# A change to a kernel

A Trainium2 kernel in raw Bass. Each change is traced through the code before it is run; then its result is given, and at the end why.

## The inputs

The reference program's inputs, by name, type and shape:

~~~text
x: float32 [8, 1024, 128]
adj: int32 [1024, 1024]
L0_gnn_Wq: float32 [128, 128]
L0_gnn_bq: float32 [128]
L0_gnn_Wk: float32 [128, 128]
L0_gnn_bk: float32 [128]
L0_gnn_Wv: float32 [128, 128]
L0_gnn_bv: float32 [128]
L0_gnn_Wo: float32 [128, 128]
L0_gnn_bo: float32 [128]
L0_gnn_gamma: float32 [128]
L0_gnn_beta: float32 [128]
L0_ffn_gate_w: float32 [128, 8]
L0_ffn_gate_b: float32 [8]
L0_ffn_W1: float32 [8, 128, 256]
L0_ffn_b1: float32 [8, 256]
L0_ffn_W2: float32 [8, 256, 128]
L0_ffn_b2: float32 [8, 128]
~~~

## The kernel

This version passes the check below. Parts that the changes do not touch are left out, as marked.

~~~python
from contextlib import ExitStack
import concourse.bass as bass
from concourse import mybir
ALU = mybir.AluOpType
ACT = mybir.ActivationFunctionType
AX = mybir.AxisListType
F32 = mybir.dt.float32
F16 = mybir.dt.float16
BF16 = mybir.dt.bfloat16
I32 = mybir.dt.int32
U32 = mybir.dt.uint32
P = 128
WSCALE = 256.0
QKSCALE = 64.0
EPS = 1e-5
LIMIT = 10.0
RSQRT_MAGIC = float(0x5F3759DF - 0x400000)
NEWTON = 3
STAT_STEPS = 7 + 3 * NEWTON
def gnn_moe(nc, x, adj, Wq, bq, Wk, bk, Wv, bv, Wo, bo, gamma, beta, gate_w, gate_b, W1, b1, W2, b2, out):
    NB, N, D = x.shape
    T = N // P
    HEADS, DH = 4, 32
    E, _, HID = W1.shape
    KH = HID // P
    HALF = N // 2
    TH = T // 2
    STEPS = 2 * T
# ... lines 29 to 35 stand in the diff
    QSCALE = float(DH) ** -0.5
    SCORE = QKSCALE * QKSCALE
    ctx = ExitStack()
    with ctx:
        def sb(name, shape, dt):
            return ctx.enter_context(nc.sbuf_tensor(name, shape, dt))
        def sem(name):
            return ctx.enter_context(nc.semaphore(name))
        ident = sb("ident", [P, P], F32)
        identb = sb("identb", [P, P], BF16)
        expert_no = sb("expert_no", [P, E], F32)
        vec = sb("vec", [P, E * KH + 3], F32)
        qk_bias = sb("qk_bias", [P, 2], F32)
        bo_parts = sb("bo_parts", [1, 2, P], F16)
        bo_sum = sb("bo_sum", [1, P], F32)
        ones_row = sb("ones_row", [1, P], F16)
        bv_total = sb("bv_total", [P, 1], F32)
        wqkv_hi = sb("wqkv_hi", [P, 3, P], F16)
        wqkv_lo = sb("wqkv_lo", [P, 3, P], F16)
        woT = sb("woT", [P, P], F32)
        rows_bc = sb("rows_bc", [P, 3, P], F32)
        gate_b_bc = sb("gate_b_bc", [P, E], F32)
# ... lines 58 to 74 stand in the diff
        qk_hi = sb("qk_hi", [P, 4, HALF], F16)
        qk_lo = sb("qk_lo", [P, 4, HALF], F16)
        qstack = sb("qstack", [P, 2, HEADS, N], F16)
        kstack = sb("kstack", [P, 2, HEADS, N], F16)
        v_sb = sb("v_sb", [P, 2, T, P], F32)
        gather = sb("gather", [P, 2, GROUP, DH], F32)
        prob_ring = sb("prob_ring", [P, 4 * HEADS * HALF], F32)
        probs = prob_ring[:, :].rearrange("p (r h n) -> p r h n", r=4, h=HEADS)
        clip_buf = prob_ring[:, 0:2 * HEADS * HALF]
# ... lines 84 to 90 stand in the diff
        res = sb("res", [P, 2, TH, P], F32)
        wqkvo_raw = res[:, 0, :, :]
        stats = sb("stats", [P, 4 * T, 6], F32)
        mean, shift, msq, var_e, rstd = [
            sb(name, [P, NB * T], F32) for name in ("mean", "shift", "msq", "var_e", "rstd")]
        shift2 = sb("shift2", [P, 2, TH], F32)
        stats2 = sb("stats2", [P, TH, 6], F32)
# ... lines 98 to 104 stand in the diff
        def from_limit(first, *dims):
            size = 1
            for d in dims:
                size *= d
            flat = limit[:, :, :].rearrange("p t n -> p (t n)").bitcast(F32)[:, first:first + size]
            return flat.rearrange("p (a b) -> p a b", b=dims[-1]) if len(dims) == 2 else flat
        TILES = NB * T
        SPANS = (slice(0, TILES - T), slice(TILES - T, TILES))
        mean_b, msq_b, var_b, rstd_b, shift_b = mean, msq, var_e, rstd, shift
        gsum = from_limit(0, TILES)
        stats_b = from_limit(TILES * (3 + 6 * E), TILES, 6)
        logit, top, top_at, gprob, pick0, pick1 = [from_limit(TILES * (1 + E * i), TILES, E) for i in range(6)]
        top_at = top_at.bitcast(U32)
        top_no = from_limit(TILES * (1 + 6 * E), TILES, 2)
        x2T_hi = qstack[:, :, :, :].rearrange("p a h n -> p (a h n)").rearrange("p (c n) -> p c n", n=HALF)
        x2T_lo = kstack[:, :, :, :].rearrange("p a h n -> p (a h n)").rearrange("p (c n) -> p c n", n=HALF)
        cw_flat = xn[:, 2, 0:TH, :].rearrange("p t d -> p (t d)")
        cw_all = cw_flat.rearrange("p (t e) -> p t e", e=E)
        cw_chunks = cw_flat.rearrange("p (c t e) -> p c t e", t=TH, e=E)
        xn2 = xn[:, 0, :, :].rearrange("p (r t) d -> p r t d", t=TH)
        cw = sb("cw", [P, 2, TH, E], F32)
        cw_s = sb("cw_s", [P, 2, TH, E], F32)
        cwT = rspread[0:E, 0, :]
        score_ps = ctx.enter_context(nc.psum_tensor("score_ps", [P, 4, HALF], F32))
        sum_ps = ctx.enter_context(nc.psum_tensor("sum_ps", [P, 2, HALF], F32))
        side_ps = ctx.enter_context(nc.psum_tensor("side_ps", [P, 2, HALF], F32))
        den_ps = side_ps[:, 1, 0:HALF // 2]
        logits_ps = score_ps[:, 0, :].rearrange("p (c n) -> p c n", n=TH * E)
        qk_dram = nc.dram_tensor("qk_dram", (4, P, N), F16, kind="Internal").ap()
        den_dram = nc.dram_tensor("den_dram", (2, P, HALF // 2), F32, kind="Internal").ap()
        def side(i):
            return side_ps[:, i, :]
        def side_tiles(i):
            return side_ps[:, i, :].rearrange("p (t d) -> p t d", t=TH)
        consts_ready = sem("consts_ready")
        w_loaded = sem("w_loaded")
        rows_loaded = sem("rows_loaded")
        adj_loaded = [sem(f"adj_loaded{t}") for t in range(T)]
        ffn_w_loaded = sem("ffn_w_loaded")
        w_turned = sem("w_turned")
        w_split = sem("w_split")
# ... lines 146 to 149 left out
        ffn_step = sem("ffn_step")
# ... lines 151 to 170 left out
        ctx_done = sem("ctx_done")
        den_added = sem("den_added")
        ctx_copied = sem("ctx_copied")
        rinv_ready = sem("rinv_ready")
        rinv_stored = sem("rinv_stored")
        rspread_loaded = [sem(f"rspread_loaded{j}") for j in range(GROUP)]
        scaled_ready = sem("scaled_ready")
        chunk_added = sem("chunk_added")
# ... lines 179 to 211 left out
        LAST = NB - 1
        CONSTS = 3 + E + 2 * GROUP + 2
        CHUNKS = 2 * NB
        MIDDLE = NB // 2
        GATE_OPS = 11
        BATCHES = (range(0, 1), range(1, NB - 4), range(NB - 4, NB))
        def wait(eng, s, value):
            if not isinstance(value, int) or value > 0:
                eng.wait_ge(s, value)
        def bodies(eng, body):
            body(0)
            with eng.Fori(0, (NB - 2) // 2) as i:
                body(2 * i + 1, 1)
                body(2 * i + 2, 0)
            body(LAST)
        def batches(body):
            for b in range(NB):
                body(b)
        out_v = out.rearrange("b (c t p) d -> b c p t d", c=2, t=TH)
        def from_all(v, b, t):
            return v.rearrange("p (b t) -> p b t", t=T)[:, b, t:t + 1]
        def x1_tiles(b):
            return x1[:, b, :].rearrange("p (t d) -> p t d", t=T)
        block = ctx.enter_context(nc.Block())
        @block.sync
        def _(sp):
            def load_x(i):
                first, end = BATCHES[i].start, BATCHES[i].stop
                sp.dma_start(x1[:, first:end, :].rearrange("p b (t d) -> p (b t) d", d=D),
                             x[first:end].rearrange("b (t p) d -> p (b t) d", p=P)).then_inc(x_loaded[i], 16)
            load_x(0)
            for i, w in enumerate((Wq, Wk, Wv, Wo)):
                sp.dma_start(wqkvo_raw[:, i, :], w).then_inc(w_loaded, 16)
            sp.dma_start(vec_raw[0:E * KH, :], b1.rearrange("e (k p) -> (e k) p", p=P)).then_inc(w_loaded, 16)
            for i, v in enumerate((bq, bk, bv)):
                sp.dma_start(vec_raw[E * KH + i:E * KH + i + 1, :], v.rearrange("(o d) -> o d", o=1)).then_inc(w_loaded, 16)
            load_x(1)
            adj_v = adj.rearrange("(t p) k -> p t k", t=T)
            for t in range(T):
                sp.dma_start(adj_raw[t], adj_v[:, t, :]).then_inc(adj_loaded[t], 16)
            for i, v in enumerate((bo, gamma, beta)):
                sp.dma_start(rows_bc[:, i, :], v.partition_broadcast(P)).then_inc(rows_loaded, 16)
            sp.dma_start(gate_b_bc[:], gate_b.partition_broadcast(P)).then_inc(rows_loaded, 16)
# ... lines 255 to 290 stand in the diff
            with sp.Fori(0, NB) as b:
                store(b, 0)
                store(b, 1)
            sp.wait_ge(stored[0], 16 * NB)
            sp.wait_ge(stored[1], 16 * NB)
        @block.gpsimd
        def _(pool):
            pool.memset(ident[:], 0.0).then_inc(consts_ready, 1)
            pool.memset(identb[:], 0.0).then_inc(consts_ready, 1)
            pool.memset(gather[:], 0.0).then_inc(consts_ready, 1)
            pool.memset(shift2[:], 0.0).then_inc(x1_ready, 1)
            pool.memset(neg_half[:], -0.5).then_inc(rstd2_ready, 1)
            pool.memset(ones_row[:], 1.0).then_inc(bo_step, 1)
            for e in range(E):
                pool.memset(expert_no[:, e:e + 1], float(e)).then_inc(consts_ready, 1)
            pool.wait_ge(consts_ready, 3)
            for c in range(2):
                for j in range(GROUP):
                    pool.memset(gather[:, c, j, 2 * j + c:DH:2 * GROUP], 1.0).then_inc(consts_ready, 1)
            for m in (ident, identb):
                pool.affine_select(out=m[:], in_=m[:], compare_op=ALU.not_equal, fill=1.0, base=0,
                                   pattern=[[-1, P]], channel_multiplier=1).then_inc(consts_ready, 1)
            def add_beta(bb):
                pool.wait_ge(xn_ready, 2 * bb + 2)
                pool.tensor_tensor(x1_tiles(bb), x1_tiles(bb), rows_bc[:, 2:3, :].to_broadcast([P, T, P]),
                                   ALU.add).then_inc(x_beta_ready, 1)
            def normalise(b, s):
# ... lines 318 to 325 stand in the diff
                else:
                    pool.wait_ge(chunk_added, g)
                    pool.tensor_tensor(fresh, fresh, by, ALU.mult).then_inc(scaled_ready, 1)
                    pool.wait_ge(scaled_ready, (T - 1) * n + k)
                    if k == T - 1:
                        wait(pool, wo_done, n - 1)
                    pool.tensor_tensor(ctxT[:, half, :] if k == T - 1 else ctx_acc[:], ctx_acc[:], fresh,
                                       ALU.add).then_inc(chunk_added, 1)
            def post_root(n):
                pool.wait_ge(moments2_ready, n + 1)
                wait(pool, y_ready, n - 1)
                pool.tensor_scalar(rstd2[:, n % 2, :], moments2[:, n % 2, :, 1], EPS, 1.0, ALU.add,
                                   ALU.mult).then_inc(rstd2_ready, 1)
                pool.tensor_scalar(shift2[:, n % 2, :], moments2[:, n % 2, :, 0], -1.0, 1.0, ALU.mult, ALU.mult)
                pool.wait_ge(rstd2_ready, 2 * n + 2)
                pool.tensor_tensor(rstd2[:, n % 2, :], rstd2[:, n % 2, :], neg_half[:], ALU.pow).then_inc(rstd2_ready, 1)
                pool.wait_ge(rstd2_ready, 2 * n + 3)
                pool.tensor_tensor(shift2[:, n % 2, :], shift2[:, n % 2, :], rstd2[:, n % 2, :],
                                   ALU.mult).then_inc(shift2_ready, 1)
            def post_final(b, half):
                n = 2 * b + half
                pool.wait_ge(x_beta_ready, b + 1)
                pool.wait_ge(y_ready, n + 1)
                pool.tensor_tensor(res[:, half, :, :], res[:, half, :, :], rows_bc[:, 1:2, :].to_broadcast([P, TH, P]),
                                   ALU.mult).then_inc(y_scaled, 1)
                pool.wait_ge(y_scaled, n + 1)
                x1_half = x1[:, b, half * HALF:half * HALF + HALF].rearrange("p (t d) -> p t d", t=TH)
                pool.tensor_tensor(x1_half, res[:, half, :, :], x1_half, ALU.add).then_inc(x1_ready, 1)
            pool.wait_ge(rows_loaded, 16 * 6)
            add_beta(0)
            pool.tensor_scalar(gate_raw[:], gate_raw[:], WSCALE, 1.0, ALU.mult, ALU.mult).then_inc(gate_step, 1)
            pool.wait_ge(gate_step, 1)
            pool.tensor_scalar(gate_hi[:], gate_raw[:], 1.0, 1.0, ALU.mult, ALU.mult).then_inc(gate_step, 1)
            pool.wait_ge(gate_step, 2)
            pool.tensor_tensor(gate_lo[:], gate_raw[:], gate_hi[:], ALU.subtract).then_inc(gate_step, 1)
            def split_ffn(n, hi, lo):
                pool.wait_ge(ffn_w_loaded, 16 * 2)
                pool.tensor_scalar(w_raw[n], w_raw[n], WSCALE, 1.0, ALU.mult, ALU.mult).then_inc(ffn_step, 1)
                pool.wait_ge(ffn_step, 3 * n + 1)
                pool.tensor_scalar(hi, w_raw[n], 1.0, 1.0, ALU.mult, ALU.mult).then_inc(ffn_step, 1)
                pool.wait_ge(ffn_step, 3 * n + 2)
                pool.tensor_tensor(lo, w_raw[n], hi, ALU.subtract).then_inc(ffn_step, 1)
            def body(b, par=None):
                par = b % 2 if par is None else par
                first, last = isinstance(b, int) and b == 0, isinstance(b, int) and b == LAST
                second = isinstance(b, int) and b == 1
                for s in range(STEPS):
                    if s == 0 and not first and not second:
                        post_root(2 * b - 3)
                    if s == 12 and not first:
                        post_root(2 * b - 2)
                    if s >= LAG:
                        normalise(b, s - LAG)
                    elif not first:
                        normalise(b - 1, s - LAG + STEPS)
                    if s == 5 and not first and not second:
                        post_final(b - 2, 1)
                    if s == 14 and not first:
# ... lines 384 to 395 stand in the diff
                    post_root(2 * LAST - 1)
                if s == STEPS - 4:
                    post_root(2 * LAST)
                normalise(LAST, s)
                if s == STEPS - LAG + 2:
                    post_final(LAST - 1, 1)
                if s == STEPS - 2:
# ... lines 403 to 408 stand in the diff
                    pool.tensor_tensor(hid_lo[:, u % 4, k, :], hid[:, u % 4, k, :], hid_hi[:, u % 4, k, :],
                                       ALU.subtract).then_inc(hid_lo_ready, 1)
            def body_b(b, par=None):
                for half in range(2):
                    for u in range(E):
                        hid_low(2 * b + half, u)
            bodies(pool, body_b)
        @block.scalar
        def _(act):
            act.wait_ge(w_turned, 1)
            for i, scale in enumerate((QKSCALE * QSCALE, QKSCALE, WSCALE)):
                ins = act.activation(wqkv_hi[:, i, :], side_tiles(0)[:, i, :], ACT.Copy, scale=scale)
            ins.then_inc(w_split, 1)
            act.activation(woT[:], side_tiles(0)[:, 3, :], ACT.Copy).then_inc(w_split, 1)
            act.wait_ge(w_turned, 2)
            act.activation(vec[:], side(1)[:, 0:E * KH + 3], ACT.Copy).then_inc(w_split, 1)
            act.activation(qk_bias[:, 0:1], side(1)[:, E * KH:E * KH + 1], ACT.Copy, scale=QKSCALE * QSCALE)
            act.activation(qk_bias[:, 1:2], side(1)[:, E * KH + 1:E * KH + 2], ACT.Copy, scale=QKSCALE).then_inc(w_split, 1)
            act.activation(bv_total[:], side(1)[:, E * KH + 2:E * KH + 3], ACT.Copy, scale=float(T)).then_inc(w_split, 1)
            def prep_xn(bb, tiles):
                if tiles[0] == 0:
                    act.wait_ge(shift_ready, min(bb, 2) + 1)
                    wait(act, res_ready, 2 * (bb - 2))
                for t in tiles:
                    ins = act.activation(xn[:, bb % 3, t, :], x1_tiles(bb)[:, t, :], ACT.Identity,
                                         bias=from_all(shift[:, :], bb, t), scale=from_all(rstd[:, :], bb, t))
                    if t % TH == TH - 1:
                        ins.then_inc(xn_ready, 1)
            def post_y(n, tiles):
                if tiles[0] == 0:
                    act.wait_ge(shift2_ready, n + 1)
                for t in tiles:
                    ins = act.activation(res[:, n % 2, t, :], res[:, n % 2, t, :], ACT.Identity,
                                         bias=shift2[:, n % 2, t:t + 1], scale=rstd2[:, n % 2, t:t + 1])
                if tiles[-1] == TH - 1:
                    ins.then_inc(y_ready, 1)
            def xT_high(bb, c, bank=0):
                act.wait_ge(xT_done, 2 * bb + c + 1)
                act.activation(xT_hi[:, c, :], side(bank), ACT.Copy).then_inc(xT_hi_ready, 1)
            def qk_high(bb, i, bank=0):
                act.wait_ge(qk_proj_done, 4 * bb + i + 1)
                wait(act, parts_stored, 64 * (bb - 1) + 32 * (i // 2 + 1))
                act.activation(qk_hi[:, i, :], side(bank), ACT.Identity,
                               bias=qk_bias[:, i // 2:i // 2 + 1]).then_inc(qk_hi_ready, 1)
            def store_parts(bb, i):
                for part, (ready, src) in enumerate(((qk_hi_ready, qk_hi), (qk_lo_ready, qk_lo))):
                    act.wait_ge(ready, 4 * bb + 2 * i + 2)
                    act.dma_start(qk_dram[2 * i + part].rearrange("p (c n) -> p c n", c=2),
                                  src[:, 2 * i:2 * i + 2, :]).then_inc(parts_stored, 16)
            def stack_parts(bb, par, i):
                both = isinstance(bb, int) and bb == 0
                act.wait_ge(parts_stored, 64 * bb + (64 if both else 32 * i + 32))
                dst, order = ((qstack, (0, 0, 1, 1)), (kstack, (0, 1, 0, 1)))[i]
                for r, part in enumerate(order):
                    if r == 0:
                        wait(act, qk_done, 2 * STEPS * (bb - 1))
                    act.dma_start(dst[DH * r:DH * r + DH, par, :, :],
                                  qk_dram[2 * i + part].rearrange("(h d) n -> d h n", h=HEADS)).then_inc(stacked, 16)
            def v_copy(bb, par, c, bank=0):
                act.wait_ge(v_proj_done, 2 * bb + c + 1)
                act.activation(v_sb[:, par, c * TH:c * TH + TH, :], side_tiles(bank), ACT.Copy,
                               scale=1.0 / WSCALE).then_inc(v_ready, 1)
            def ctx_copy(b, s):
# ... lines 472 to 478 stand in the diff
                xT_high(0, c, c)
            for i in range(4):
                qk_high(0, i, i % 2)
            for c in range(2):
                v_copy(0, 0, c, c)
            for i in range(2):
                store_parts(0, i)
            for k in range(T):
                if k == 3:
                    for i in range(2):
                        stack_parts(0, 0, i)
                act.wait_ge(mask_turned, k + 1)
                act.activation(limit[:, k, :], side(k % 2).bitcast(BF16), ACT.Copy,
                               bias=-LIMIT * SCORE).then_inc(limit_ready, 1)
            def exp(b, s, u):
                act.wait_ge(clip_done, 2 * STEPS * b + 2 * s + u + 1)
                act.activation(probs[:, s % 4, 2 * u:2 * u + 2, :], probs[:, s % 4, 2 * u:2 * u + 2, :],
                               ACT.Exp, scale=1.0 / SCORE).then_inc(exp_done, 1)
            def body(b, par=None):
                par = b % 2 if par is None else par
                first, last = isinstance(b, int) and b == 0, isinstance(b, int) and b == LAST
                second = isinstance(b, int) and b == 1
                for s in range(STEPS):
                    exp(b, s, 0)
                    if s > DEPTH:
                        ctx_copy(b, s - DEPTH - 1)
                    elif not first:
                        ctx_copy(b - 1, s - DEPTH - 1 + STEPS)
                    if not last:
                        if s in (2, 3):
                            xT_high(b + 1, s - 2)
                        if s in (4, 5, 6, 7):
                            qk_high(b + 1, s - 4)
                        if s in (10, 11):
                            v_copy(b + 1, 1 - par, s - 10)
                    exp(b, s, 1)
                    if not last:
                        if s in (0, 1):
                            prep_xn(b + 1, range(s * TH, s * TH + TH))
                        if s in (9, 11):
                            stack_parts(b + 1, 1 - par, (s - 9) // 2)
                        if s in (7, 9):
                            store_parts(b + 1, (s - 7) // 2)
                    if s == 3 and not first and not second:
                        post_y(2 * b - 3, range(TH))
                    if s in (12, 13) and not first:
                        post_y(2 * b - 2, (range(0, 2), range(2, TH))[s - 12])
            batches(body)
            for s in range(STEPS - DEPTH - 1, STEPS):
# ... lines 528 to 530 left out
            def xn2_even(b):
                wait(act, x2T_done, 2 * b - 1)
# ... lines 533 to 536 left out
            def x2T_high(b, half):
                c = 2 * b + half
                act.wait_ge(x2T_done, c + 1)
                act.activation(x2T_hi[:, c, :], sum_ps[:, half, :], ACT.Copy).then_inc(x2T_hi_ready, 1)
            def gate_weights(c, half):
                wait(act, acc_done, E * (c - 1))
                act.activation(cw[:, half, :, :], cw_chunks[:, c, :, :], ACT.Copy)
                act.activation(cw_s[:, half, :, :], cw_chunks[:, c, :, :], ACT.Copy,
                               scale=1.0 / WSCALE).then_inc(cw_copied, 1)
            def cwT_copy(c):
                act.wait_ge(cwT_done, c + 1)
                wait(act, b2_done, c)
                act.activation(cwT, side(1)[0:E, :], ACT.Copy).then_inc(cwT_ready, 1)
            def gelu(c, u):
                n = E * c + u
                for k in range(KH):
                    act.wait_ge(z_done, 2 * n + k + 1)
                    if k == 0:
                        wait(act, hid_lo_ready, 2 * (n - 3))
                    act.activation(hid[:, u % 4, k, :], score_ps[:, 2 * (u % 2) + k, :], ACT.Gelu,
                                   bias=vec[:, KH * u + k:KH * u + k + 1], scale=1.0 / WSCALE).then_inc(gelu_done, 1)
# ... lines 558 to 594 left out
        def _(dve):
            def rsqrt(part, bb, n, st, mean, sq, var_, y, shift, step, done):
                at = STAT_STEPS * bb
                if part == 0:
                    dve.wait_ge(step, at + 1)
# ... lines 600 to 602 left out
                    dve.wait_ge(step, at + 2)
                    dve.tensor_tensor(sq[:, 0:n], sq[:, 0:n], sq[:, 0:n], ALU.mult).then_inc(step, 1)
                    dve.tensor_scalar(mean[:, 0:n], mean[:, 0:n], -0.5, None, ALU.mult)
                if part == 1:
                    dve.wait_ge(step, at + 3)
                    dve.scalar_tensor_tensor(out=var_[:, 0:n], in0=sq[:, 0:n], scalar=D / 4.0, in1=var_[:, 0:n],
                                             op0=ALU.mult, op1=ALU.add).then_inc(step, 1)
                    dve.wait_ge(step, at + 4)
                    dve.tensor_scalar(var_[:, 0:n], var_[:, 0:n], 0.5 / D, 0.5 * EPS, ALU.mult, ALU.add).then_inc(step, 1)
                if part == 2:
                    dve.wait_ge(step, at + 5)
                    dve.tensor_scalar(y[:, 0:n].bitcast(I32), var_[:, 0:n].bitcast(I32), 1, None,
                                      ALU.logical_shift_right).then_inc(step, 1)
                    dve.wait_ge(step, at + 6)
                    dve.tensor_scalar(y[:, 0:n].bitcast(I32), y[:, 0:n].bitcast(I32), -1.0, RSQRT_MAGIC,
                                      ALU.mult, ALU.add).then_inc(step, 1)
                if part >= 3:
                    i = part - 3
                    dve.wait_ge(step, at + 7 + 3 * i)
                    dve.tensor_tensor(sq[:, 0:n], y[:, 0:n], y[:, 0:n], ALU.mult).then_inc(step, 1)
                    dve.wait_ge(step, at + 8 + 3 * i)
                    dve.scalar_tensor_tensor(out=sq[:, 0:n], in0=sq[:, 0:n], scalar=-1.0, in1=var_[:, 0:n],
                                             op0=ALU.mult, op1=ALU.mult).then_inc(step, 1)
                    dve.wait_ge(step, at + 9 + 3 * i)
                    dve.scalar_tensor_tensor(out=y[:, 0:n], in0=sq[:, 0:n], scalar=1.5, in1=y[:, 0:n],
                                             op0=ALU.add, op1=ALU.mult).then_inc(step, 1)
                    if i == NEWTON - 1:
                        dve.wait_ge(step, at + STAT_STEPS)
# ... lines 631 to 652 left out
            def clip(b, s, u):
                dve.wait_ge(qk_done, 2 * STEPS * b + 2 * s + u + 1)
                if u == 0:
                    wait(dve, ctx_done, STEPS * b + s - 3)
                    wait(dve, den_added, STEPS * b + s - 3)
                k, half = s % T, s // T
                dve.scalar_tensor_tensor(
                    out=probs[:, s % 4, 2 * u:2 * u + 2, :], in0=score_ps[:, 2 * u:2 * u + 2, :], scalar=-LIMIT * SCORE,
                    in1=limit[:, k:k + 1, half * HALF:half * HALF + HALF].to_broadcast([P, 2, HALF]),
                    op0=ALU.max, op1=ALU.min).then_inc(clip_done, 1)
            def invert(b, i):
                G = GROUPS * b + i
                dve.wait_ge(den_added, GROUP * (G + 1))
                wait(dve, rinv_stored, 16 * G)
                dve.reciprocal(rinv[:], den_ps).then_inc(rinv_ready, 1)
            def post_res(b, half):
                n = 2 * b + half
                dve.wait_ge(wo_done, n + 1)
                wait(dve, x1_ready, n)
                dve.tensor_tensor(res[:, half, :, :], side_tiles(0), xn[:, b % 3, half * TH:half * TH + TH, :],
                                  ALU.add).then_inc(res_ready, 1)
            def post_stats(n):
                dve.wait_ge(res_ready, n + 1)
                wait(dve, moments2_ready, n)
# ... lines 677 to 679 left out
            def post_moments(n):
                dve.wait_ge(stats2_done, n + 1)
                wait(dve, shift2_ready, n - 1)
# ... lines 683 to 704 left out
            dve.tensor_tensor(bo_sum[:], sum_ps[0:1, 0, 0:P], rows_bc[0:1, 0, :], ALU.add).then_inc(bo_step, 1)
# ... lines 706 to 709 left out
            def body(b, par=None):
                par = b % 2 if par is None else par
                first, last = isinstance(b, int) and b == 0, isinstance(b, int) and b == LAST
                second = isinstance(b, int) and b == 1
                for s in range(STEPS):
                    if first and s < T:
                        dve.wait_ge(limit_ready, s + 1)
                    if first and s == 0:
# ... lines 718 to 724 left out
                    if not first:
# ... lines 726 to 731 left out
                    if s % GROUP == 2:
                        if s > GROUP:
                            invert(b, s // GROUP - 1)
                        elif not first:
                            invert(b - 1, GROUPS - 1)
                    clip(b, s, 1)
                    if first and s in (9, 10, 11, 13):
                        i = (9, 10, 11, 13).index(s)
                        prep_stats(2, BATCHES[2][i:i + 1])
                    if first and s == 14:
                        prep_rsqrt(2)
            batches(body)
            invert(LAST, GROUPS - 1)
# ... lines 745 to 747 left out
            def x1_half(b, half):
                return x1[:, b, half * HALF:half * HALF + HALF].rearrange("p (t d) -> p t d", t=TH)
            def xn2_odd(b):
                wait(dve, x2T_done, 2 * b)
# ... lines 752 to 755 left out
            def x2T_low(b, half):
                c = 2 * b + half
                dve.wait_ge(x2T_hi_ready, c + 1)
                dve.tensor_tensor(x2T_lo[:, c, :], sum_ps[:, half, :], x2T_hi[:, c, :], ALU.subtract).then_inc(x2T_lo_ready, 1)
# ... lines 760 to 768 left out
            def gate(i, chunks):
                span, at = SPANS[i], GATE_OPS * i
                n = span.stop - span.start
                z, prob, biggest, places, numbers = [v[:, span, :] for v in (logit, gprob, top, top_at, top_no)]
                first, second, total = pick0[:, span, :], pick1[:, span, :], gsum[:, span]
# ... lines 774 to 780 left out
                dve.wait_ge(gate_dve, at + 1)
                dve.tensor_reduce(total, z, AX.X, ALU.max).then_inc(gate_dve, 1)
                dve.wait_ge(gate_dve, at + 2)
# ... lines 784 to 786 left out
                dve.wait_ge(gate_dve, at + 4)
                dve.reciprocal(total, total).then_inc(gate_dve, 1)
                dve.wait_ge(gate_dve, at + 5)
                dve.tensor_tensor(prob, z, per_tile(total), ALU.mult).then_inc(gate_dve, 1)
                dve.wait_ge(gate_dve, at + 6)
# ... lines 792 to 794 left out
                dve.wait_ge(gate_dve, at + 7)
# ... lines 796 to 798 left out
                dve.wait_ge(gate_dve, at + 8)
                dve.tensor_copy(numbers, places[:, :, 0:2]).then_inc(gate_dve, 1)
                dve.wait_ge(gate_dve, at + 9)
                for j, pick in enumerate((first, second)):
# ... lines 803 to 806 left out
                dve.wait_ge(gate_dve, at + 10)
                dve.tensor_tensor(first, first, second, ALU.add).then_inc(gate_dve, 1)
                dve.wait_ge(gate_dve, at + 11)
                dve.tensor_tensor(cw_all[:, span, :], first, prob, ALU.mult).then_inc(cw_ready, 1)
            def b_start(b, half):
                c = 2 * b + half
                dve.wait_ge(b2_done, c + 1)
                wait(dve, stored[half], 16 * b)
                dve.tensor_tensor(acc[:, half, :, :], side_tiles(0), x1_half(b, half), ALU.add).then_inc(acc_start, 1)
            def hid_high(c, u):
                n = E * c + u
                wait(dve, y_done, n - 3)
                for k in range(KH):
                    dve.wait_ge(gelu_done, 2 * n + k + 1)
                    dve.tensor_copy(hid_hi[:, u % 4, k, :], hid[:, u % 4, k, :]).then_inc(hid_hi_ready, 1)
            def add_up(c, half, u):
# ... lines 823 to 828 left out
                for t in range(TH):
                    ins = dve.scalar_tensor_tensor(out=acc[:, half, t, :], in0=sum_ps[:, u % 2, t * P:t * P + P],
# ... lines 831 to 846 left out
            dve.wait_ge(exp_done, 2 * STEPS * NB)
            dve.wait_ge(den_added, STEPS * NB)
            dve.wait_ge(ctx_done, STEPS * NB)
# ... lines 850 to 867 left out
            dve.wait_ge(x1_ready, 2 * NB + 1)
# ... lines 869 to 877 left out
        def _(pe):
# ... lines 879 to 889 left out
            pe.matmul(side(1)[:, 0:E * KH + 3], vec_raw, ident[0:E * KH + 3, 0:E * KH + 3],
# ... lines 891 to 906 left out
            def scores(b, par, s, u):
# ... lines 908 to 910 left out
                wait(pe, clip_done, 2 * STEPS * b + 2 * s + u - 1)
                for h in (2 * u, 2 * u + 1):
                    ins = pe.matmul(score_ps[:, h, :], kstack[:, par, h, k * P:k * P + P],
                                    qstack[:, par, h, half * HALF:half * HALF + HALF], start=True, stop=True)
                ins.then_inc(qk_done, 1)
            def contexts(b, par, s):
                k, g = s % T, STEPS * b + s
# ... lines 918 to 920 left out
                wait(pe, ctx_copied, g - 1)
                for h in range(HEADS):
                    head = slice(DH * h, DH * h + DH)
                    ins = pe.matmul(sum_ps[head, s % 2, :], v_sb[:, par, k, head], probs[:, s % 4, h, :],
                                    start=True, stop=True, tile_position=(0, DH * h))
                ins.then_inc(ctx_done, 1)
            def denominators(b, s):
                j = s % GROUP
                if j == 0:
                    wait(pe, rinv_ready, GROUPS * b + s // GROUP)
                pe.wait_ge(exp_done, 2 * (STEPS * b + s) + 2)
                for c in range(2):
                    for h in range(HEADS):
                        ins = pe.matmul(den_ps[DH * h:DH * h + DH, :], gather[:, c, j, :],
                                        probs[:, s % 4, h, c * (HALF // 2):(c + 1) * (HALF // 2)],
                                        start=(j == 0 and c == 0), stop=(j == GROUP - 1 and c == 1),
                                        tile_position=(0, DH * h))
                ins.then_inc(den_added, 1)
            def wo(n):
# ... lines 940 to 942 left out
                pe.wait_ge(chunk_added, T * (n + 1))
# ... lines 944 to 958 left out
            pe.matmul(sum_ps[0:1, 0, 0:P], bv_total[:], woT[:], start=True, stop=True).then_inc(bo_done, 1)
# ... lines 960 to 970 left out
            def body(b, par=None):
                par = b % 2 if par is None else par
                first, last = isinstance(b, int) and b == 0, isinstance(b, int) and b == LAST
                m, n, bb = 2 * b - 1, 2 * b, b + 1
                def next_scores(s, u):
                    if s + 1 < STEPS:
# ... lines 977 to 979 left out
                def old_contexts(s):
                    if s >= DEPTH:
                        contexts(b, par, s - DEPTH)
                    elif not first:
                        contexts(b - 1, 1 - par, s - DEPTH + STEPS)
                def old_denominators(s):
                    if s >= DEPTH:
                        denominators(b, s - DEPTH)
                    elif not first:
                        denominators(b - 1, s - DEPTH + STEPS)
                for s in range(STEPS):
                    next_scores(s, 0)
                    if s == 0 and first:
                        pe.wait_ge(limit_ready, T)
                    if not last:
                        if s == 2:
                            wait(pe, res_ready, m - 1)
# ... lines 997 to 1006 left out
                    if s == 8 and not first:
# ... lines 1008 to 1012 left out
                    if s == 10 and not last:
                        if first:
# ... lines 1015 to 1021 left out
                    if s == 12 and not first:
# ... lines 1023 to 1027 left out
                    if s % GROUP == (DEPTH - 1) % GROUP:
# ... lines 1029 to 1036 left out
            for s in range(STEPS - DEPTH, STEPS):
# ... lines 1038 to 1041 left out
            def x2T(b, half):
                c = 2 * b + half
                pe.wait_ge((xn2_even_ready, xn2_odd_ready)[half], b + 1)
                wait(pe, x2T_lo_ready, c - 1)
                for t in range(TH):
                    ins = turn(sum_ps[:, half, t * P:t * P + P], xn2[:, half, t, :], ident[:])
                ins.then_inc(x2T_done, 1)
            def gate(c):
                pe.wait_ge(x2T_lo_ready, c + 1)
                for t in range(TH):
                    ins = three(logits_ps[:, c, t * E:t * E + E], x2T_hi[:, c, t * P:t * P + P],
                                x2T_lo[:, c, t * P:t * P + P], gate_hi[:], gate_lo[:])
                ins.then_inc(gate_done, 1)
            def turn_cw(c, half):
                pe.wait_ge(cw_copied, c + 1)
                wait(pe, cwT_ready, c)
                for t in range(TH):
                    ins = turn(side(1)[0:E, t * P:t * P + P], cw[:, half, t, :], ident[:])
                ins.then_inc(cwT_done, 1)
            def weighted_b2(c):
                pe.wait_ge(cwT_ready, c + 1)
                wait(pe, acc_start, c)
                for t in range(TH):
                    ins = pe.matmul(side_tiles(0)[:, t, :], cwT[:, t * P:t * P + P], b2_sb[:], start=True, stop=True)
                ins.then_inc(b2_done, 1)
            def hidden(c, u):
                n = E * c + u
                wait(pe, gelu_done, 2 * n - 2)
                for k in range(KH):
                    three(score_ps[:, 2 * (u % 2) + k, :], w1_hi[:, u, k * P:k * P + P], w1_lo[:, u, k * P:k * P + P],
                          x2T_hi[:, c, :], x2T_lo[:, c, :]).then_inc(z_done, 1)
            def second(c, u):
                n = E * c + u
                pe.wait_ge(hid_lo_ready, 2 * n + 2)
                wait(pe, acc_done, n - 1)
                for t in range(TH):
                    for k in range(KH):
                        cols = slice(t * P, t * P + P)
                        hi, lo = hid_hi[:, u % 4, k, cols], hid_lo[:, u % 4, k, cols]
                        dst = sum_ps[:, u % 2, cols]
                        pe.matmul(dst, hi, w2_hi[:, u, k, :], start=(k == 0), stop=False)
                        pe.matmul(dst, hi, w2_lo[:, u, k, :], start=False, stop=False)
                        ins = pe.matmul(dst, lo, w2_hi[:, u, k, :], start=False, stop=(k == KH - 1))
                ins.then_inc(y_done, 1)
# ... lines 1086 to 1092 stand in the diff
                if not (isinstance(b, int) and b == 0):
                    gate(2 * b - 2)
                    gate(2 * b - 1)
            turn_rows(0)
            with pe.Fori(1, MIDDLE) as b:
                turn_rows(b)
            pe.wait_ge(res_ready, 2 * LAST + 1)
            wo(2 * LAST + 1)
            with pe.Fori(MIDDLE, LAST) as b:
                turn_rows(b)
            gate(2 * LAST - 2)
            gate(2 * LAST - 1)
            x2T(LAST, 0)
            x2T(LAST, 1)
            pe.wait_ge(gate_dve, 1)
            gate(2 * LAST)
# ... lines 1109 to 1114 stand in the diff
            weighted_b2(0)
            def body_b(b, par=None):
                for half in range(2):
                    c = 2 * b + half
                    final = half == 1 and isinstance(b, int) and b == LAST
                    for u in range(E):
                        if u + 2 < E:
                            hidden(c, u + 2)
                        elif not final:
                            hidden(c + 1, u + 2 - E)
                        if not final:
                            if u == 3:
                                turn_cw(c + 1, 1 - half)
                            if u == 6:
                                weighted_b2(c + 1)
                        second(c, u)
            bodies(pe, body_b)
_INS = ["x", "adj", "L0_gnn_Wq", "L0_gnn_bq", "L0_gnn_Wk", "L0_gnn_bk", "L0_gnn_Wv", "L0_gnn_bv", "L0_gnn_Wo",
        "L0_gnn_bo", "L0_gnn_gamma", "L0_gnn_beta", "L0_ffn_gate_w", "L0_ffn_gate_b", "L0_ffn_W1", "L0_ffn_b1",
        "L0_ffn_W2", "L0_ffn_b2"]
def kernel(**inputs):
    import numpy as np
    import concourse.bacc as bacc
    from concourse.bass_utils import run_bass_kernel_spmd
    nc = bacc.Bacc("TRN2", target_bir_lowering=False, num_devices=1)
    arrays, args = {}, []
    for name in _INS:
        a = np.ascontiguousarray(inputs[name])
        arrays[f"in_{name}"] = a
        args.append(nc.dram_tensor(f"in_{name}", a.shape, mybir.dt.from_np(a.dtype), kind="ExternalInput").ap())
    out = nc.dram_tensor("out_x", inputs["x"].shape, F32, kind="ExternalOutput").ap()
    gnn_moe(nc, *args, out)
    r = run_bass_kernel_spmd(nc, [arrays], core_ids=[0])
    return r.results[0]["out_x"]
~~~

## The check

Each version is built for the chip and then run in the instruction-level simulator with its race detector on. The run must end, and the outputs must be finite and agree with the reference within bounds. A version can fail by a data race, a semaphore race, a deadlock, NaN or inf, wrong values, a read of memory that it has not written, or a refusal by the build. The simulator fills memory that was never written with NaN and refuses most reads of bytes that still belong to an earlier tile.

## Change 1, to the kernel above

~~~diff
--- before.py
+++ after.py
@@ -29,7 +29,7 @@
     STACKS = 8
     GROUP = 4
     GROUPS = STEPS // GROUP
-    RING = 2 * GROUP
+    RING = 3 * GROUP
     DEPTH = 2
     LAG = GROUP + 5
     assert D == P and HEADS * DH == D and N == 1024 and HALF == 512 and KH == 2 and E == 8
@@ -58,17 +58,12 @@
         gate_raw = sb("gate_raw", [P, E], F32)
         gate_hi = sb("gate_hi", [P, E], F16)
         gate_lo = sb("gate_lo", [P, E], F16)
-        w1_hi = sb("w1_hi", [P, E, HID], F16)
-        w1_lo = sb("w1_lo", [P, E, HID], F16)
-        w2_hi = sb("w2_hi", [P, E, KH, P], F16)
-        w2_lo = sb("w2_lo", [P, E, KH, P], F16)
         b2_sb = sb("b2_sb", [E, P], F32)
         limit = sb("limit", [P, T, N], BF16)
         x1 = sb("x1", [P, NB, T * P], F32)
         ctx_sb = sb("ctx_sb", [P, RING, HALF], F32)
         adj_raw = [x1[:, NB - 4 + t, :].bitcast(I32) for t in range(4)] + \
             [ctx_sb[:, 2 * t:2 * t + 2, :].rearrange("p r n -> p (r n)").bitcast(I32) for t in range(T - 4)]
-        w_raw = [x1[:, NB - 4 + 2 * i:NB - 2 + 2 * i, :].rearrange("p b n -> p (b n)") for i in range(2)]
         xn = sb("xn", [P, 3, T, P], F32)
         xT_hi = sb("xT_hi", [P, 2, HALF], F16)
         xT_lo = sb("xT_lo", [P, 2, HALF], F16)
@@ -84,7 +79,12 @@
         prob_buf = prob_ring[:, 2 * HEADS * HALF:4 * HEADS * HALF]
         mask20 = clip_buf.bitcast(BF16).rearrange("p (t k q) -> p t k q", t=T, k=T)
         rinv = sb("rinv", [P, HALF // 2], F32)
-        rspread = sb("rspread", [P, GROUP, HALF], F32)
+        rspread = sb("rspread", [P, 2 * GROUP, HALF], F32)
+        w1_hi, w1_lo = [rspread[:, GROUP + 2 * i:GROUP + 2 * i + 2, :].rearrange("p r n -> p (r n)").bitcast(F16)
+                        .rearrange("p (e h) -> p e h", e=E) for i in range(2)]
+        w2_hi, w2_lo = [ctx_sb[:, 2 * GROUP + 2 * i:2 * GROUP + 2 * i + 2, :].rearrange("p r n -> p (r n)").bitcast(F16)
+                        .rearrange("p (e k d) -> p e k d", e=E, k=KH) for i in range(2)]
+        w_raw = [clip_buf[:, E * HID * i:E * HID * (i + 1)] for i in range(2)]
         ctx_acc = sb("ctx_acc", [P, HALF], F32)
         ctxT = sb("ctxT", [P, 2, HALF], F32)
         vec_raw = ctxT[0:E * KH + 3, 0, 0:P]
@@ -98,7 +98,7 @@
         moments2 = sb("moments2", [P, 2, TH, 2], F32)
         neg_half = sb("neg_half", [P, TH], F32)
         rstd2 = sb("rstd2", [P, 2, TH], F32)
-        hid = ctx_sb[:, :, :].rearrange("p (r k) n -> p r k n", k=KH)
+        hid = ctx_sb[:, 0:2 * GROUP, :].rearrange("p (r k) n -> p r k n", k=KH)
         acc = clip_buf[:, 0:2 * HALF].rearrange("p (r t d) -> p r t d", r=2, t=TH)
         hid_hi = prob_buf[:, 0:2 * KH * HALF].bitcast(F16).rearrange("p (r k n) -> p r k n", r=4, k=KH)
         hid_lo = prob_buf[:, 2 * KH * HALF:4 * KH * HALF].bitcast(F16).rearrange("p (r k n) -> p r k n", r=4, k=KH)
@@ -255,36 +255,36 @@
             sp.dma_start(gate_raw[:], gate_w).then_inc(rows_loaded, 16)
             sp.dma_start(b2_sb[:], b2).then_inc(rows_loaded, 16)
             sp.wait_ge(mask_made, T)
-            sp.dma_start(w_raw[0].rearrange("p (e h) -> p e h", e=E),
-                         W1.rearrange("e d h -> d e h")).then_inc(ffn_w_loaded, 16)
-            sp.dma_start(w_raw[1].rearrange("p (e k d) -> p e k d", e=E, k=KH),
-                         W2.rearrange("e (k p) d -> p e k d", p=P)).then_inc(ffn_w_loaded, 16)
+            load_x(2)
             def spread(b, i, pairs=range(GROUP // 2)):
                 G = GROUPS * b + i
                 if pairs[0] == 0:
                     sp.wait_ge(rinv_ready, G + 1)
-                    wait(sp, rspread_loaded[GROUP // 2 - 1], 16 * (G - 1))
                     sp.dma_start(den_dram[i % 2], rinv[:]).then_inc(rinv_stored, 16)
                     sp.wait_ge(rinv_stored, 16 * G + 16)
                 rows = den_dram[i % 2].rearrange("(h m i r) q -> h m i (r q)", h=HEADS, i=GROUP // 2, r=GROUP)
                 for j in pairs:
-                    wait(sp, chunk_added, GROUP * (G - 1) + 2 * j + 2)
-                    sp.dma_start(rspread[:, 2 * j:2 * j + 2, :],
+                    wait(sp, chunk_added, GROUP * (G - 2) + 2 * j + 2)
+                    at = GROUP * (i % 2) + 2 * j
+                    sp.dma_start(rspread[:, at:at + 2, :],
                                  rows[:, 0, j:j + 1, :].to_broadcast([HEADS, DH, 2 * HALF])
-                                 ).then_inc(rspread_loaded[j], 16)
+                                 ).then_inc(rspread_loaded[at // 2], 16)
             def body(b, par=None):
                 par = b % 2 if par is None else par
                 first, last = isinstance(b, int) and b == 0, isinstance(b, int) and b == LAST
                 if not first:
                     spread(b - 1, GROUPS - 1)
                 spread(b, 0)
-                if first:
-                    sp.wait_ge(ffn_step, 6)
-                    load_x(2)
                 spread(b, 1)
                 spread(b, 2)
             batches(body)
             spread(LAST, GROUPS - 1)
+            sp.wait_ge(ctx_done, STEPS * NB)
+            sp.wait_ge(den_added, STEPS * NB)
+            sp.dma_start(w_raw[0].rearrange("p (e h) -> p e h", e=E),
+                         W1.rearrange("e d h -> d e h")).then_inc(ffn_w_loaded, 16)
+            sp.dma_start(w_raw[1].rearrange("p (e k d) -> p e k d", e=E, k=KH),
+                         W2.rearrange("e (k p) d -> p e k d", p=P)).then_inc(ffn_w_loaded, 16)
             def store(b, half):
                 sp.wait_ge(acc_done, E * (2 * b + half + 1))
                 sp.dma_start(out_v[b, half], acc[:, half, :, :]).then_inc(stored[half], 16)
@@ -318,8 +318,8 @@
                 g, k, half = STEPS * b + s, s % T, s // T
                 n = 2 * b + half
                 pool.wait_ge(ctx_copied, g + 1)
-                pool.wait_ge(rspread_loaded[s % GROUP // 2], 16 * (GROUPS * b + s // GROUP + 1))
-                fresh, by = ctx_sb[:, s % RING, :], rspread[:, s % GROUP, :]
+                pool.wait_ge(rspread_loaded[s % (2 * GROUP) // 2], 16 * (GROUPS // 2 * b + s // (2 * GROUP) + 1))
+                fresh, by = ctx_sb[:, g % RING, :], rspread[:, s % (2 * GROUP), :]
                 if k == 0:
                     wait(pool, chunk_added, g)
                     pool.tensor_tensor(ctx_acc[:], fresh, by, ALU.mult).then_inc(chunk_added, 1)
@@ -384,12 +384,6 @@
                         post_final(b - 1, 0)
                     if s == 9 and not last:
                         add_beta(b + 1)
-                    if s == 0 and first:
-                        split_ffn(0, w1_hi[:, :, :].rearrange("p e h -> p (e h)"),
-                                  w1_lo[:, :, :].rearrange("p e h -> p (e h)"))
-                    if s == 4 and first:
-                        split_ffn(1, w2_hi[:, :, :, :].rearrange("p e k d -> p (e k d)"),
-                                  w2_lo[:, :, :, :].rearrange("p e k d -> p (e k d)"))
             batches(body)
             for s in range(STEPS - LAG, STEPS):
                 if s == STEPS - LAG:
@@ -403,6 +397,8 @@
                     post_final(LAST, 0)
             post_root(2 * LAST + 1)
             post_final(LAST, 1)
+            split_ffn(0, w1_hi.rearrange("p e h -> p (e h)"), w1_lo.rearrange("p e h -> p (e h)"))
+            split_ffn(1, w2_hi.rearrange("p e k d -> p (e k d)"), w2_lo.rearrange("p e k d -> p (e k d)"))
             def hid_low(c, u):
                 for k in range(KH):
                     pool.wait_ge(hid_hi_ready, 2 * (E * c + u) + k + 1)
@@ -472,7 +468,7 @@
                 g = STEPS * b + s
                 act.wait_ge(ctx_done, g + 1)
                 wait(act, chunk_added, g - RING + 1)
-                act.activation(ctx_sb[:, s % RING, :], sum_ps[:, s % 2, :], ACT.Copy).then_inc(ctx_copied, 1)
+                act.activation(ctx_sb[:, g % RING, :], sum_ps[:, s % 2, :], ACT.Copy).then_inc(ctx_copied, 1)
             act.wait_ge(w_split, 5)
             prep_xn(0, range(T))
             for c in range(2):
@@ -1086,7 +1082,6 @@
             pe.wait_ge(ctx_copied, STEPS * NB)
             pe.wait_ge(clip_done, 2 * STEPS * NB)
             pe.wait_ge(gate_step, 3)
-            pe.wait_ge(ffn_step, 6)
             def turn_rows(b):
                 x2T(b, 0)
                 x2T(b, 1)
@@ -1109,6 +1104,7 @@
             gate(2 * LAST + 1)
             pe.wait_ge(gate_dve, GATE_OPS + 1)
             pe.wait_ge(res_ready, 2 * NB)
+            pe.wait_ge(ffn_step, 6)
             hidden(0, 0)
             hidden(0, 1)
             turn_cw(0, 0)
~~~

### Trace

1. Hunks in order.
- `RING` goes from 8 to 12, so `ctx_sb` has 12 slots.
- The four standalone weight tensors go. `w1_hi/lo` become views of `rspread` slots 4-7, `w2_hi/lo` views of `ctx_sb` slots 8-11, and `w_raw` views of `clip_buf` instead of `x1`. `rspread` doubles to 8 slots.
- `hid` is restricted to `ctx_sb` slots 0-7.
- On SP: `load_x(2)` moves up; `spread` loses its wait on `rspread_loaded[GROUP // 2 - 1]`, its `chunk_added` wait is relaxed by one group, and its slot and semaphore follow group parity; the FFN weight loads move after the last `spread`.
- On Pool: `normalise` indices change, and the splits move after `post_final(LAST, 1)`.
- On ACT: `ctx_copy` uses `g % RING`.
- On PE: `wait_ge(ffn_step, 6)` moves from before the x2T loop to just before `hidden(0, 0)`.

2. Space and shapes. `ctx_sb` grows by 4 * 512 * 4 = 8192 bytes per partition and `rspread` by the same. The four removed fp16 tensors held 2048 elements each, 4 * 4096 = 16384 bytes. The net is zero. Two slots are 1024 fp32, or 2048 fp16 after the bitcast, which equals E * HID = 2048 and E * KH * P = 2048. `clip_buf` is 2 * 4 * 512 = 4096 elements, so the two `w_raw` halves of 2048 fit exactly.

3. Early `load_x(2)`. Its target `x1[NB-4:NB]` held `adj_raw[0..3]`. The line `sp.wait_ge(mask_made, T)` still stands in front, and `w_raw` no longer lies there. The lines that build the mask are left out, but the same wait guarded the old weight load into the same bytes. No printed access to those batches precedes it without `x_loaded[2]`; the body of `prep_stats` is not printed.

4. The ring of `ctx_sb`. ACT writes `g % 12` after `chunk_added >= g - 11`, so chunk g-12 has been consumed. For g = 12 the wait is for 1: chunk 0 is finished and slot 0 is free. For g = 16 (b = 1, s = 0) the slot is 4 and the wait is 5, chunk 4. Pool reads the same `g % RING` with the same g after `ctx_copied >= g + 1`. `batches` is a Python loop, so g is an integer. The adjacency rows in slots 0-7 lie where they did before. This index is sound.

5. The slots and counts of `rspread`. GROUPS = 4, so i % 2 is the parity of G. G = 0 fills slots 0-3 on semaphores 0 and 1; G = 1 fills slots 4-7 on semaphores 2 and 3; G = 2 returns to slots 0-3. Pool at b = 0, s = 4 waits on `rspread_loaded[2] >= 16` and reads slot 4. At s = 8 it waits on semaphore 0 for 32, the second load there. At b = 1, s = 12 it waits on semaphore 2 for 16 * (2 + 1 + 1) = 64; G = 1, 3, 5, 7 give four loads. Reuse by G = 2, j = 0 waits for `chunk_added >= 2`, so chunks 0 and 1 have read slots 0 and 1. The next increment of each semaphore lies behind that same wait, after the waits on its earlier value have passed. SBUF slots and semaphores are consistent.

6. The removed wait. Was anything else guarded by `wait(sp, rspread_loaded[GROUP // 2 - 1], 16 * (G - 1))`? It stood before `sp.dma_start(den_dram[i % 2], rinv[:])`. `den_dram` still has only two rows. Row 0 is stored by G = 0, read by the two broadcast loads of G = 0, and stored again by G = 2. The loads must finish reading before that store.

7. Before the change there were two guards. For G = 2 the removed wait asked for 16 on semaphore 1. Also, `spread` of G = 1 waited for `chunk_added >= 4 * 0 + 4` in j = 1, and Pool reaches that only after both loads of G = 0. After the change G = 1 waits for 4 * (1 - 2) + 2j + 2 = -2 and 0, and the helper `wait` emits nothing for such values. The wait for `chunk_added >= 2` in G = 2 stands after the store. So SP itself waits, between the loads of G = 0 and the store of G = 2, only on `rinv_ready` 2, `rinv_stored` 32 and `rinv_ready` 3.

8. Does `rinv_ready >= 3` carry the order? `invert(0, 2)` runs on DVE at s = 14 after `den_added >= 12` and `rinv_stored >= 32`. The latter counts stores only. `den_added` 12 comes from the denominators of steps 0-11, which need `exp_done` 24, hence `clip` of step 11, which needs `ctx_done` 8 and `den_added` 8. Contexts of step 7 need `ctx_copied` 6. ACT's copies wait for `chunk_added >= g - 11`; by the second exp of step 11 it has copied g = 8, where g - 11 is negative and nothing is emitted. DVE at s = 14 passes `clip(0, 14, 0)` too, with `ctx_done` 11, which likewise needs no chunk.

9. Other carriers. The printed waits on `rspread_loaded` are Pool's alone; those on `chunk_added` are SP, ACT, Pool and PE's `wo`. `wo(0)` needs chunk 7, and PE issues it only in the next batch, after `denominators(0, 12)`, which waits for `rinv_ready` 3; it cannot precede `invert(0, 2)`. `post_root` and `post_final` do not run in the first batch. `add_beta(1)` follows `normalise(0, 0)` on Pool, yet the printed wait on `x_beta_ready` is Pool's own. Lines 718-731 of DVE and 1015-1021 of PE are left out, but no printed semaphore brings chunk 3 back by then.

10. Does the shared SP queue order them? The Trainium skill's DMA page says that nothing orders DMAs across the 16 engines and that the completion semaphore is the available ordering. It also says the engine count follows the slowest dimension: the store has 128 partitions and spreads over 16 engines, while the load's leading dimension is HEADS = 4, so at most 4. Most of the store therefore runs on engines that the load does not use, and ring order cannot help. The accesses to `den_dram[0]` are unordered: a read by G = 0 and a write by G = 2. The pattern recurs at later groups: G waits in G - 1 for group G-3 only.

11. FFN weights in `clip_buf`. SP waits for `ctx_done` and `den_added` at STEPS * NB, so every read of `probs` has ended, and those reads follow the exp writes. `acc` overlaps `w_raw[0]`, but `b_start` needs `b2_done`, and PE passes `wait_ge(ffn_step, 6)` before `weighted_b2(0)`. That closes.

12. The splits' targets. `rspread` 4-7 and `ctx_sb` 8-11 are last read by `normalise`. `post_final(LAST, 1)` waits on `y_ready`, which follows `res_ready`, `wo_done` and `chunk_added >= T * (n + 1)`, all reads complete. `cwT` uses slot 0 and `hid` slots 0-7, disjoint from the weights. PE reads the weights only in `hidden` and `second`, after the moved wait. No wait cycle appears: SP needs only attention steps, and Pool needs only SP.

13. Weighing. Space, indices, weight aliasing and the moved waits hold. The fault is the WAR on `den_dram`, first at G = 2, with no printed chain ordering it. In time the load is about eight steps older than the store, so values would probably stay right; the race detector should meet the missing order. The doubt is whether the detector counts the common SP queue as an order. The forecast is a data race.

Verdict before the run: it fails with a data race (chance of passing: 29 in 100).

### Result

The version passed the check. It also gave the right result on a Trainium2 chip.

## Why change 1 passed

A near version deadlocked:

~~~text
DeadlockException: Deadlock detected!
simulate(): machine quiescent with 17 timeline(s) still parked — deadlock:
  core 0 I-10648: parked on SemWait { wait: SyncWait { sync_type: semaphore, id: 118, ant_name: Some("ffn_step"), wait_mode: sem_ge_imm, wait_value: Some(6), wait_reg: None }, receive_overhead_ns: 12 }
  core 0 I-1329: parked on SemWait { wait: SyncWait { sync_type: semaphore, id: 157, ant_name: Some("moments2_ready"), wait_mode: sem_ge_imm, wait_value: Some(16), wait_reg: None }, receive_overhead_ns: 8 }
[cut]
~~~

From that version to this one:

~~~diff
--- before.py
+++ after.py
@@ -1083,5 +1083,4 @@
             pe.wait_ge(clip_done, 2 * STEPS * NB)
             pe.wait_ge(gate_step, 3)
-            pe.wait_ge(ffn_step, 6)
             def turn_rows(b):
                 x2T(b, 0)
@@ -1106,4 +1105,5 @@
             pe.wait_ge(gate_dve, GATE_OPS + 1)
             pe.wait_ge(res_ready, 2 * NB)
+            pe.wait_ge(ffn_step, 6)
             hidden(0, 0)
             hidden(0, 1)
~~~

The place most likely to break is PE's `pe.wait_ge(ffn_step, 6)`. Change 1 puts `split_ffn` on Pool after `post_root(2 * LAST + 1)`, which waits for `moments2_ready` at 2 * LAST + 2. That count needs DVE's `res_ready`, which needs `wo_done` from PE's last `wo(2 * LAST + 1)`. The near version kept the `ffn_step` wait before `turn_rows` and that `wo`. PE then waited for Pool while Pool waited for PE. The message shows both ends: `ffn_step` parked at 6, `moments2_ready` at 16, which is `post_root(15)` and gives NB = 8. The passing version waits only after `pe.wait_ge(res_ready, 2 * NB)`, just before `hidden(0, 0)`, the first reader of the weights. The rule is from the code: in-order streams must hold no wait cycle. In the old kernel the splits ran in the first batch, so the early wait was harmless.

Reuse of `den_dram` also holds. SP waits for `rinv_stored` 32, the store of G = 1, before storing G = 2. By the Trainium skill's DMA page, a later descriptor's completion on one engine's queue means the earlier ones have finished reading. The 128-partition store likely spreads over all 16 engines, so it covers those of the G = 0 loads.

The trace in hindsight. Steps 7, 8 and 10 produced the false finding. Step 7 lists `rinv_stored` 32, and step 8 sets it aside with "The latter counts stores only". Step 10 compares the G = 0 loads with the G = 2 store alone and assumes that nothing but their own semaphores can show the loads finished. The store of G = 1 lies between them on the same SP queue, and `sp.wait_ge(rinv_stored, 16 * G + 16)` waits for all of it. The DMA page's sentence on finished reading turns that into an order for the read of `den_dram[0]`. The version has no such race, so step 13's "no printed chain ordering it" is false as well.

Step 12 is also wrong: "Pool needs only SP". Pool's `post_root(2 * LAST + 1)` needs `moments2_ready`, hence PE's `wo`, as the step's own earlier sentence implies. The cycle was therefore never tested, although the moved wait was its whole point. Reading PE's tail, `wo(2 * LAST + 1)` before the moved wait, closes it.

To carry over. When producing work moves to the end of one engine's stream, check that each wait for it stands after whatever that stream still needs from the waiting engine. Before calling a DRAM buffer's reuse by DMA unordered, look for a waited-on later DMA on the same queue that covers the same engines, since its completion means the earlier reads are finished.
